# A change to a kernel

A Trainium2 kernel in raw Bass. Each change is traced through the code before it is run; then its result is given, and at the end why.

## The kernel

This version passes the check below. Parts that the changes do not touch are left out, as marked.

~~~python
from contextlib import ExitStack
import concourse.bass as bass
from concourse import mybir
P = 128
D = 256
K = 20
G = 4
GE = G * P
EPS = 1e-5
FAR = 1 << 24
MSG = D + 1
KA = K + 1
ROW = D + 1 + KA + 1
PS0, NA0 = D + 1, ROW - 1
HC = D + 1
BN = 6
KM = BN * KA
RES = P // BN
QN = RES * BN
SG = 16
ST = SG // G
UN = 4
# ... lines 23 to 28 left out
I32 = mybir.dt.int32
U32 = mybir.dt.uint32
U8 = mybir.dt.uint8
ENG = mybir.EngineType
class Chain:
    def __init__(self, eng, sem):
        self.eng, self.sem, self.done, self.taken = eng, sem, 0, 0
# ... lines 36 to 45 left out
def at(a, i, n=1, step=1):
# ... lines 47 to 53 left out
def gnn_program(nc, io, V, E, EP):
# ... lines 55 to 57 left out
    ET = E // EP
# ... lines 59 to 63 left out
    NBK = -(-V // BN)
    LO = 32
    HI = -(-(NT * P) // (BN * LO))
    BP = HI * LO
    NS = -(-((E + P * NBK) // P) // (SG * UN)) * UN
    TE = NS * SG
    BLK = E // P + 1
    MP = -(-TE // P)
    TM = MP * P
# ... lines 73 to 78 left out
    SPARE = max(MASKW, NA + G * MSG)
    assert E == EP * ET and ET == SL * SC and GP <= P and EP <= P and NB <= P
    with ExitStack() as ctx:
        def sb(name, shape, dt=F32):
            return ctx.enter_context(nc.sbuf_tensor(name, shape, dt))
        def sem(name):
            return ctx.enter_context(nc.semaphore(name))
        erec_dram = nc.dram_tensor("erec_dram", [BLK * P, 2], F32).ap()
        tile_dram = nc.dram_tensor("tile_dram", [TM], I32).ap()
        tilef_dram = nc.dram_tensor("tilef_dram", [2, TM], F32).ap()
        first_dram = nc.dram_tensor("first_dram", [2, BP], F32).ap()
        sums_of_dram = nc.dram_tensor("sums_of_dram", [BP * BN], F32).ap()
        m_dram = nc.dram_tensor("m_dram", [NT * P, KA * HC], F32).ap()
# ... lines 92 to 99 left out
        ps = ctx.enter_context(nc.psum_tensor("ps", [P, 8, 512], F32))
        arena_n = sb("arena_n", [P, max(2 * NA, SPARE + P + 14 * NB + 1 + 8 * SC)])
        arena_r = sb("arena_r", [P, 6 * ET])
# ... lines 103 to 119 left out
        before = arena_n[:, SPARE:SPARE + P]
# ... lines 121 to 140 left out
        scan, prod = [c(ET)[0:EP] for _ in range(2)], [c(ET)[0:EP] for _ in range(2)]
        lo_f, hi_f = scan
        lohi_i = prod[0].bitcast(I32)
        recs = arena_r[0:EP, 0:4 * ET]
        erecs = arena_r[0:EP, 4 * ET:6 * ET]
# ... lines 146 to 162 stand in the diff
        whh_t = c(2 * 3 * D)
        c = cutter(arena_e)
        dst_i, src_i = c(ET)[0:EP].bitcast(I32), c(ET)[0:EP].bitcast(I32)
        w_f, dloc = c(ET)[0:EP], c(ET)[0:EP]
# ... lines 167 to 174 left out
        row_of = c(2, NX)[0:1].bitcast(I32)
        left = c(2, NX)
        w0_t, wt, tr2, row, wk = c(2 * D), c(2, ROW), c(2, D), c(ROW), c(3, 2, D)
        c = cutter(arena_e)
# ... lines 179 to 191 stand in the diff
        xf, xr = [[c(D) for _ in range(2)] for _ in range(2)]
        cat, tr4, cat_t, rz, bih_r, bhh_r, bcr_r = c(2 * D), c(4 * P), c(4 * P), c(2 * D), c(3 * D), c(3 * D), c(D)
# ... lines 194 to 212 left out
        oh = sb("oh", [P, 4, GE + 32])
# ... lines 214 to 216 left out
        digit_i, digit_f = sb("digit_i", [P, 2], I32), sb("digit_f", [P, 2])
        idxq = sb("idxq", [P, 4, G], I32)
        idxs = sb("idxs", [P, UN, SG], I32)
# ... lines 220 to 226 stand in the diff
        gap = sb("gap", [P, 1])
        block_of, node_of = sb("block_of", [P, MP], I32), sb("node_of", [P, MP])
# ... lines 229 to 235 left out
        st = sb("st", [P, 16])
        junk = sb("junk", [P, 2, HC])
        y_sb, x1_sb = junk[:, 0, 0:D], junk[:, 1, 0:D]
        lgx = sb("lgx", [P, 2, SG])
        mrow, mold = sb("mrow", [P, 2]), sb("mold", [P, 2])
        mgs, mks, dif, fac, fack = (sb(n, [P, 1]) for n in ("mgs", "mks", "dif", "fac", "fack"))
        var, std, rstd = sb("var", [P, 2, SG]), sb("std", [P, 2, SG]), sb("rstd", [P, 2, SG])
        s_in, s_wt, s_w0, s_x = sem("edges_loaded"), sem("weights_loaded"), sem("w0_loaded"), sem("x_loaded")
# ... lines 244 to 255 left out
        s_rowld, s_recs = sem("rows_and_left_loaded"), sem("records_loaded")
# ... lines 257 to 273 left out
        n_pjt, n_pjts, n_m, n_ma, n_md, n_nb, n_m0, n_m1 = (sem("n_" + n) for n in (
            "pj_turned", "pj_turned_sbuf", "m_rows", "m_rows_act", "m_rows_dve", "m_last_row",
            "m_low_stored", "m_high_stored"))
        e_feat = [[sem(f"e_rows{u}{q}") for q in range(ST)] for u in range(2)]
        e_mld = [sem(f"e_m_loaded{q}") for q in range(ST)]
        e_idx, e_oh, e_a, e_t, e_at, e_h, e_sq, e_sd, e_rs, e_hg, e_clip = (sem("e_" + n) for n in (
            "indices", "onehots", "products", "turned", "turned_sbuf", "linear", "squares", "deviation", "rstd",
            "scaled", "clipped"))
        e_x, e_t1, e_mr, e_e1, e_t2, e_ohx = (sem("e_" + n) for n in (
            "logits", "logits_t", "row_max", "exponentials", "exponentials_t", "weighted_onehots"))
        e_pk, e_pc, e_ps = (sem("e_" + n) for n in (
            "kron_summed", "context_summed", "rows_of_tiles"))
        e_cm, e_t3, e_dif, e_exc, e_t4, e_cx, e_k2, e_acc = (sem("e_" + n) for n in (
# ... lines 287 to 293 stand in the diff
            "turned_sbuf", "gates", "sigmoid", "candidate", "tanh"))
        f_var2, f_std2 = sem("f_last_variances"), sem("f_last_deviations")
        f_var, f_std, f_cat, f_ct, f_cts, f_lin, f_out, f_st = (sem("f_" + n) for n in (
            "variance", "deviation", "features", "features_t", "features_t_sbuf", "linear", "result", "stored"))
# ... lines 298 to 300 left out
        def last_loop(engine, body, before=None, after=None):
# ... lines 302 to 316 left out
        def tiles_of(engine, order, g, n):
            _, v = nc.values_load_multi_w_load_instructions(
                tile_of[0:1, order, bass.ds(g, n)], engines=[engine], min_val=0, max_val=NT - 1,
                skip_runtime_bounds_check_because="the map is clamped to the last tile")
            return v
        def first_rows(order, g, n):
            _, v = nc.values_load_multi_w_load_instructions(
                row_of[0:1, order, bass.ds(g, n)], engines=[ENG.SP], min_val=0, max_val=E,
                skip_runtime_bounds_check_because="the rows are clamped to the edges' number")
# ... lines 326 to 333 left out
        def past(engine, sem, n):
            if not isinstance(n, int) or n > 0:
                engine.wait_ge(sem, n)
        def own(a):
            return a[:, 0:4 * (GE // 4 + BN)].rearrange("p (s x) -> p s x", s=ST)[:, :, 0:GE // 4].rearrange(
                "p s (j y) -> p s j y", j=G)[:, :, :, 0:BN]
        def own_rows(a):
# ... lines 341 to 350 stand in the diff
            return it * UN + k // ST, (k // ST) % UN, k % ST
        block = ctx.enter_context(nc.Block())
        @block.sync
        def _(sp):
            sp.dma_start(dst_i, io["dst"].rearrange("(p t) -> p t", p=EP)).then_inc(s_in, 16)
            sp.dma_start(next_i[0:EP - 1, :], io["dst"].rearrange("(p t) -> p t", p=EP)[1:EP, 0:1],
                         allow_slow_non_contiguous=True).then_inc(s_next, 16)
            sp.dma_start(src_i, io["src"].rearrange("(p t) -> p t", p=EP)).then_inc(s_in, 16)
            sp.dma_start(w_f, io["edge_weight"].rearrange("(p t) -> p t", p=EP)).then_inc(s_in, 16)
            def map_edge_tiles():
                sp.wait_ge(s_tmap, 1)
                sp.dma_start(tile_dram.rearrange("(p m) -> p m", p=P), trow_i).then_inc(s_tmapst, 16)
# ... lines 363 to 374 left out
            for k in range(2):
# ... lines 376 to 378 left out
                for i in range(2):
                    sp.dma_start(map_dram[2 * k + i].rearrange("(c p) -> p c", c=4), tmap_i[0:GP, 2 * k + i, :],
                                 allow_slow_non_contiguous=True).then_inc(s_mapst, 16)
                sp.dma_start(left_dram[k].rearrange("(c p) -> p c", c=4), left_f[0:GP, k, :],
                             allow_slow_non_contiguous=True).then_inc(s_mapst, 16)
# ... lines 384 to 392 left out
            sp.dma_start(sums_row[:, 0, :], sums_of_dram[0:NT * P].rearrange("(t p) -> p t", p=P),
                         allow_slow_non_contiguous=True).then_inc(s_tmapld, 16)
# ... lines 395 to 397 left out
            xv = x_all.rearrange("p (t c) -> p t c", c=MSG)
            sp.dma_start(xv[:, 0:NT - 1, 0:D],
                         io["x"][0:(NT - 1) * P, :].rearrange("(t p) d -> p t d", p=P)).then_inc(s_x, 16)
            sp.wait_ge(s_xclr, 1)
# ... lines 402 to 414 stand in the diff
                sp.wait_ge(s_recs, 64 * it + HEAD)
                for u in range(4):
                    sp.dma_start(at(rec_all, it * 4 + u, 16, 16),
                                 rec_dram[bass.ds(start[u], GE), :].rearrange("(p j) f -> p (j f)", p=P)
# ... lines 419 to 421 left out
            def load_messages(g, start, u):
                sp.wait_ge(a_sum, nth(g - 4, HEAD))
                sp.dma_start(msgs[:, u].rearrange("p j c -> p (j c)"),
                             msg_dram[bass.ds(start, GE), :].rearrange("(p j) c -> p (j c)", p=P)).then_inc(a_in[u], 16)
# ... lines 426 to 430 left out
            m_rows = m_dram.rearrange("n (a c) -> (n a) c", c=HC)
# ... lines 432 to 459 left out
            def store_sums(g, u):
                sp.wait_ge(e_acc, g + 1)
# ... lines 462 to 477 stand in the diff
            with sp.Fori(1, NS // UN) as it:
                load_m(it)
            store_sums(NS - 3, NS - 3)
            store_sums(NS - 2, NS - 2)
# ... lines 482 to 488 stand in the diff
            for dst, name in ((gln_b, "g_ln"), (bln_b, "beta_ln"), (gc_b, "gc"), (bc_b, "betac")):
                sp.dma_start(dst, io["L1_gnn_" + name].partition_broadcast(P)).then_inc(f_w, 16)
            for dst, name in ((bih_r, "b_ih"), (bhh_r, "b_hh"), (bcr_r, "bc")):
                sp.dma_start(dst[0:1, :], io["L1_gnn_" + name].unsqueeze(0)).then_inc(f_w, 16)
            def load_x1(t, q):
                sp.dma_start(xf[q], rows(x1_dram, t)).then_inc(f_x, 16)
            def store(t, n=P):
                sp.wait_ge(f_out, nth(t))
                sp.dma_start(rows(io["out"], t, n), outb[0:n, :]).then_inc(f_st, 16)
# ... lines 498 to 511 left out
        def _(pool):
# ... lines 513 to 590 left out
            with pool.If(nc.values_load(moved_i[0:1, 0:1], engines=[ENG.Pool], min_val=0, max_val=E,
                                        skip_runtime_bounds_check_because="a count of edges") > 0):
# ... lines 593 to 638 left out
            def gather_rows(it):
                for u in range(UN):
                    g = it * UN + u
                    pool.wait_ge(e_idx, g + 1)
                    for i in range(SG):
                        if i % G == 0:
                            past(pool, e_pc, (g - UN) * SG + i + G)
                            past(pool, e_a, (g - 2) * ST + i // G + 1)
                            pool.sem_inc(e_gate, 1)
# ... lines 648 to 652 left out
            with pool.Fori(1, NS // UN) as it:
                gather_rows(it)
            for u in range(2):
# ... lines 656 to 662 stand in the diff
            for t in range(NT):
                if t >= 2:
# ... lines 665 to 670 left out
        def _(act):
            step = Chain(act, act_steps)
            act.wait_ge(s_wzero, 1)
            L1 = "L1_gnn_"
            act.dma_start(bk_b[:, :], io[L1 + "bk"].partition_broadcast(P)).then_inc(s_wt, 16)
# ... lines 676 to 682 stand in the diff
            act.wait_ge(s_wzero, 2)
            for u in range(K // 2):
                lo = 32 * (u % 4)
                act.dma_start(wk[lo:lo + K, u // 4, :, :],
                              io[L1 + "Wk"][2 * u * K:2 * (u + 1) * K, :].rearrange("(h k) d -> k h d", h=2)).then_inc(s_wt, 16)
            with nc.allow_non_contiguous_dma("columns of weights"):
                act.dma_start(wt[:, :, 0:D], io[L1 + "Wn"].rearrange("(c p) d -> p c d", p=P)).then_inc(s_wt, 16)
                act.dma_start(wt[:, :, D:D + 1], io[L1 + "We"][0:D, :].rearrange("(c p) d -> p c d", p=P)).then_inc(s_wt, 16)
                act.dma_start(wt[:, :, PS0:PS0 + K], io[L1 + "Wp"].rearrange("(c p) d -> p c d", p=P)).then_inc(s_wt, 16)
                act.dma_start(wt[:, :, ROW - 1:ROW], io[L1 + "We"][D:2 * D, :].rearrange("(c p) d -> p c d", p=P)).then_inc(s_wt, 16)
            act.dma_start(tr2, io["L0_gnn_W"].rearrange("(c p) d -> p c d", p=P)).then_inc(s_w0, 16)
# ... lines 694 to 700 left out
            def weigh(it):
                for u in range(4):
                    g, q = it * 4 + u, u % 2
                    act.wait_ge(m_oht, nth(g, HEAD))
                    nc.scalar.activation(oh_t[:, q, :], ps[:, q, :], ACT.Copy).then_inc(m_ohts, 1)
                    if not is_zero(it):
                        act.wait_ge(m_out[u], 16 * G * it)
                    for j in range(G):
                        act.wait_ge(m_x, nth(g * 4 + j))
                        nc.scalar.activation(msgs[:, u, j, 0:D], ps[:, 2 + j, 0:D], ACT.Copy,
                                             scale=recq[:, u, 4 * j + 2:4 * j + 3]).then_inc(m_msg, 1)
            weigh(0)
            with act.Fori(1, NG // 4) as it:
                weigh(it)
            def m_part(t, u):
# ... lines 716 to 722 stand in the diff
                nc.scalar.activation(pj_t[:, :], ps[:, 4, 0:P], ACT.Copy).then_inc(n_pjts, 1)
            def node_functions(t, m):
                for h in range(2):
                    act.wait_ge(n_t, nth(t * 2 + h))
                    nc.scalar.activation(tr2[:, h, :], ps[:, h, 0:D], ACT.Copy).then_inc(n_ts, 1)
                    if h == 0:
# ... lines 729 to 732 left out
                        nc.scalar.activation(st[:, 8:9], st[:, 7:8], ACT.Sqrt, bias=eps_c[:, :]).then_inc(n_std, 1)
# ... lines 734 to 747 left out
            act.sem_inc(n_hv, HEAD)
# ... lines 749 to 754 left out
                m_part(NT - 1, u)
            def evacuate(q):
# ... lines 757 to 778 stand in the diff
                nc.scalar.activation(e1, ps[:, 6, 0:P], ACT.Exp, scale=-1.0, bias=mrow[:, b:b + 1]).then_inc(e_e1, 1)
            def slot_exponentials(g, b):
# ... lines 781 to 785 left out
            def context_rows(g):
                act.wait_ge(e_pc, (g + 1) * SG)
                past(act, e_k2, g)
                nc.scalar.activation(ps_c, ps[:, 5, 0:MSG], ACT.Copy).then_inc(e_ps, 1)
            def kron_rows(g):
                act.wait_ge(e_pk, (g + 1) * SG)
                past(act, e_k2, g)
                nc.scalar.activation(ps_k, ps[:, 4, 0:MSG], ACT.Copy).then_inc(e_ps, 1)
            def edge_functions(it):
                for k in range(UN * ST):
                    main, turned, before = quad(it, k - 2), quad(it, k - 1), None
                    if main is not None:
                        g, u, s = main
                        before = quad(it, k - 2 - ST)
                    if before is not None and s == 0:
# ... lines 801 to 811 stand in the diff
                            kron_rows(g - 2)
                        exponentials(g - 1, (u - 1) % 2)
                    if before is not None and s == 2:
# ... lines 815 to 855 left out
        def _(dve):
            step = Chain(dve, dve_steps)
            def move(out, src):
                return nc.vector.tensor_scalar(out, src, 1.0, None, ALU.mult)
# ... lines 860 to 1035 left out
            dve.wait_ge(s_wt, 16 * 22)
# ... lines 1037 to 1039 left out
            for c in range(6):
                step(nc.vector.tensor_reduce(st[:, c:c + 1], wk[:, c // 2, c % 2, :], AX_X, ALU.add))
            step(nc.vector.tensor_reduce(st[:, 6:7], bk_b[:, :], AX_X, ALU.add))
            step(ts(st[:, 0:7], st[:, 0:7], 1.0 / D, None, ALU.mult))
            for c in range(6):
# ... lines 1045 to 1061 stand in the diff
                ts(local, local, node_of[:, m:m + 1], None, ALU.subtract).then_inc(s_local, 1)
            def turned_sources(m):
                n = turned_tiles(m)
                dve.wait_ge(s_tturn, m + 1)
                nc.vector.tensor_copy(src_of[:, m:TE:MP], ps[:, 2 + m % 2, 0:n]).then_inc(s_tsrc, 1)
# ... lines 1067 to 1108 left out
            with dve.Fori(0, NG // 4) as it:
                step.loop(held, it, 4)
                nt = tiles_of(ENG.DVE, 1, it * 4, 4)
                for u in range(4):
# ... lines 1113 to 1119 left out
                    tt(at(agg_all, nt[u], D, MSG), at(agg_all, nt[u], D, MSG), ps[:, q, 0:D], ALU.add).then_inc(a_add, 1)
            step.loop_ended(held, NG // 4, 4)
            def norm_stats(src, out):
                nc.vector.bn_stats(st[:, 0:6], src)
                dve.drain()
                nc.vector.bn_aggr(st[:, 6:8], st[:, 0:6]).then_inc(out, 1)
            def normalize(out, src, deviation, i):
                dve.wait_ge(deviation, i)
                step(nc.vector.reciprocal(st[:, 9:10], st[:, 8:9]))
# ... lines 1129 to 1147 stand in the diff
                    last_row(t, m)
                    m_part(m, 1)
                dve.wait_ge(n_lin, nth(t))
                step(stt(out=y_sb[:, :], in0=ps[:, 2, 0:D], scalar=0.0, in1=at(x_all, t, D, MSG),
# ... lines 1152 to 1190 left out
            dve.wait_ge(n_st, 32 * NT)
            step(nc.vector.memset(oh[:, :, :], 0.0))
            step(nc.vector.memset(ohx[:, :, :], 0.0))
# ... lines 1194 to 1200 stand in the diff
            step(nc.vector.memset(acc[:, :, :], 0.0))
            every = arena_r[:, 0:2 * TE].bitcast(I32)
            def take_indices(g, u):
                nc.vector.tensor_copy(idxs[:, u, :], every[:, bass.ds(g * SG, SG)]).then_inc(e_idx, 1)
            def onehots(g, u):
                past(dve, e_pk, (g - 3) * SG)
                tt(own(oh[:, u, :]),
                   local_of[:, bass.ds(g * SG, SG)].rearrange("p (s j) -> p s j", s=ST).unsqueeze(3).broadcast_to([P, ST, G, BN]),
                   iota[:, 0:BN].unsqueeze(1).unsqueeze(1).broadcast_to([P, ST, G, BN]), ALU.is_equal).then_inc(e_oh, 1)
            def products(q, it):
# ... lines 1211 to 1214 left out
                past(dve, e_t, n - 1)
                tt(prods[:, s % 2, :].rearrange("p (j n a) -> p j n a", j=G, n=BN),
# ... lines 1217 to 1231 stand in the diff
                   own(oh[:, u, :]), ALU.mult).then_inc(e_x, 1)
            def row_max(g, u):
                dve.wait_ge(e_t1, g + 1)
                nc.vector.tensor_reduce(mrow[:, u % 2:u % 2 + 1], ps[:, 6, 0:P], AX_X, ALU.min).then_inc(e_mr, 1)
            def weighted_onehots(g, u):
                dve.wait_ge(e_t2, g + 1)
                past(dve, e_pc, (g - 1) * SG)
                tt(own(ohx[:, u % 2, :]), own_rows(ps[:, 7, 0:P]), own(oh[:, u, :]), ALU.mult).then_inc(e_ohx, 1)
# ... lines 1240 to 1258 left out
            def add_slots(g, b, rounds):
# ... lines 1260 to 1262 left out
                step(stt(out=acc[0:QN, b, 0:MSG], in0=acc[0:QN, 1 - b, 0:MSG], scalar=at(keep[0:QN, :], g),
                         in1=ps[0:QN, 6, P:P + MSG], op0=ALU.mult, op1=ALU.add))
                stt(out=acc[0:QN, b, MSG:2 * MSG], in0=acc[0:QN, 1 - b, MSG:2 * MSG], scalar=fack[0:QN, :],
                    in1=ps[0:QN, 7, P:P + MSG], op0=ALU.mult, op1=ALU.add).then_inc(e_acc, 1)
            def clipped(g, u, s):
# ... lines 1268 to 1275 stand in the diff
                dve.wait_ge(e_sd, g + 1)
                past(dve, e_clip, (g - 1) * SG)
                nc.vector.reciprocal(rstd[:, u % 2, :], std[:, u % 2, :]).then_inc(e_rs, 1)
            def edge_stages(it):
                for k in range(UN * ST):
                    here, main, before, before2 = (quad(it, k - d) for d in (0, 2, 2 + ST, 2 + 2 * ST))
# ... lines 1282 to 1284 left out
                    if main is not None:
                        g, u, s = main
                        v = (u - 1) % UN
# ... lines 1288 to 1300 stand in the diff
                        clipped(g - 1, v, s)
                        if s == 1:
                            weighted_onehots(g - 1, v)
                            if before2 is not None:
# ... lines 1305 to 1387 left out
        def _(pe):
# ... lines 1389 to 1474 left out
            with pe.Fori(0, NG // 4) as it:
                for u in range(4):
# ... lines 1477 to 1479 left out
                    for j in range(G):
                        ins = mm(ps[:, q, 0:D], oh[:, q, j * P:(j + 1) * P], msgs[:, u, j, 0:D],
# ... lines 1482 to 1499 left out
            def node_products(t, m):
                pe.wait_ge(n_agg, nth(t))
                for c in range(2):
                    ins = turn(ps[:, 0, c * P:(c + 1) * P], y_sb[:, c * P:(c + 1) * P])
# ... lines 1504 to 1507 left out
                for c in range(2):
                    ins = mm(ps[:, 2, 0:D], tr2[:, 0, c * P:(c + 1) * P], w0_t[:, c * D:(c + 1) * D],
# ... lines 1510 to 1516 left out
                for c in range(2):
                    ins = turn(ps[:, 1, c * P:(c + 1) * P], x1_sb[:, c * P:(c + 1) * P])
# ... lines 1519 to 1525 left out
                for c in range(2):
                    ins = mm(ps[:, 3, 0:ROW], tr2[:, 1, c * P:(c + 1) * P], wt[:, c, :],
# ... lines 1528 to 1540 left out
            def turn_products(q):
                g, u, s = q
                n = g * ST + s
                pe.wait_ge(e_a, n + 1)
                past(pe, e_at, n)
# ... lines 1546 to 1574 stand in the diff
                    pe.wait_ge(e_ohx, g + 1)
                    past(pe, e_ps, 2 * g - 1)
                for j in range(G):
                    i = s * G + j
                    mm(ps[32 * j:32 * (j + 1), 5, 0:MSG], ohx[:, u % 2, 32 * i:32 * (i + 1)], feat[:, u, i, 0:MSG],
                       start=(s == 0), stop=(s == ST - 1)).then_inc(e_pc, 1)
            def turn_logits(g):
                pe.wait_ge(e_x, g + 1)
                past(pe, e_exc, g)
                turn(ps[:, 6, 0:P], lgm).then_inc(e_t1, 1)
            def turn_exponentials(g):
                pe.wait_ge(e_e1, g + 1)
                past(pe, e_cx, g)
                turn(ps[:, 7, 0:P], e1).then_inc(e_t2, 1)
            def turn_slot_logits(g):
# ... lines 1590 to 1598 stand in the diff
                    pe.wait_ge(e_e1, g + 2)
                    pe.wait_ge(e_ohx, g + 2)
                pe.wait_ge(e_cx, g + 1)
                pe.wait_ge(e_ps, 2 * g + 2)
                mm(ps[0:QN, 6, P:P + MSG], cb[:, 0:QN], ps_k, start=True, stop=True)
                mm(ps[0:QN, 7, P:P + MSG], cx[:, 0:QN], ps_c, start=True, stop=True).then_inc(e_k2, 1)
            def edge_products(it):
                for k in range(UN * ST):
                    turned, main, before, before2 = (quad(it, k - d) for d in (1, 2, 2 + ST, 2 + 2 * ST))
                    if main is not None:
                        g, u, s = main
# ... lines 1610 to 1624 stand in the diff
                        sum_kron(g - 1, v, s - 1)
                        if s == 1:
                            turn_exponentials(g - 1)
                            if before2 is not None:
                                sum_slots(g - 2, True)
                        if s == 2:
                            turn_slot_logits(g - 1)
# ... lines 1632 to 1638 stand in the diff
            pe.wait_ge(n_md, 5 * NT)
            edge_products(0)
            with pe.Fori(1, NS // UN) as it:
# ... lines 1642 to 1653 left out
            for b in range(6):
                for r in range(4):
                    c, o = divmod((b % 3) * 4 + r, 6)
                    ins = turn(ps[:, b, r * P:(r + 1) * P], raw_w[:, 6 * (b // 3) + o, c * P:(c + 1) * P])
                ins.then_inc(f_wp, 1)
            pe.wait_ge(f_ws, 6)
            def gates(out, lo, n, parts):
# ... lines 1661 to 1666 left out
                for i, (_, w, x) in enumerate(both):
                    for c in range(2):
                        ins = mm(out, tr4[:, (x + c) * P:(x + c + 1) * P], w[:, c * 3 * D + lo:c * 3 * D + lo + n],
                                 start=False, stop=(i == len(both) - 1 and c == 1))
                return ins
            def gate_products(t, q):
# ... lines 1673 to 1676 left out
                for c in range(2):
                    ins = turn(ps[:, 0, (2 + c) * P:(3 + c) * P], xf[q][:, c * P:(c + 1) * P])
# ... lines 1679 to 1683 left out
            def last_products(t, q):
# ... lines 1685 to 1687 left out
                for c in range(4):
                    ins = turn(ps[:, 3, c * P:(c + 1) * P], cat[:, c * P:(c + 1) * P])
# ... lines 1690 to 1693 left out
                for c in range(4):
                    ins = mm(out, cat_t[:, c * P:(c + 1) * P], wc[:, c, :], start=False, stop=(c == 3))
# ... lines 1696 to 1701 left out
def kernel(**inputs):
# ... lines 1703 to 1707 left out
    arrays, io = {}, {}
# ... lines 1709 to 1711 left out
        io[name] = nc.dram_tensor("in_" + name, a.shape, _mybir.dt.from_np(a.dtype), kind="ExternalInput").ap()
    V, E = inputs["x"].shape[0], inputs["src"].shape[0]
# ... lines 1714 to 1717 left out
~~~

## The check

Each version is built for the chip and then run in the instruction-level simulator with its race detector on. The run must end, and the outputs must be finite and agree with the reference within bounds. A version can fail by a data race, a semaphore race, a deadlock, NaN or inf, wrong values, a read of memory that it has not written, or a refusal by the build. The simulator fills memory that was never written with NaN and refuses most reads of bytes that still belong to an earlier tile.

## Change 1, to the kernel above

~~~diff
--- before.py
+++ after.py
@@ -146,17 +146,17 @@
         falls = erecs[:, 0:ET]
         c = cutter(arena_r)
         src_of, local_of = c(TE).bitcast(I32), c(TE)
-        bucket_row = local_of[0:1, :]
-        m_at = c(TE)[0:1]
-        m_row = c(TE // G)[0:1].bitcast(I32)
-        mark = arena_r[:, 3 * TE + TE // G:]
+        m_row = c(TE)[0:1].bitcast(I32)
+        mark = arena_r[:, 3 * TE:]
         c = cutter(mark)
         oh_t = c(2, GE)
         c = cutter(mark)
         block_recs = c(4, P, 2)
         c = cutter(mark)
         acc = c(2, 2 * MSG)
-        assert 3 * TE + TE // G + 4 * MSG <= 6 * ET
+        e1, cm, cb, cx, ex_c = [c(P) for _ in range(5)]
+        nb_col = c(2, SG)
+        assert 3 * TE + 4 * MSG + 5 * P + 2 * SG <= 6 * ET
         rec_all = agg_all[:, 0:NX * 16]
         c = cutter(arena_r)
         raw_w, wih_t, wc = c(12, D), c(2 * 3 * D), c(4, D)
@@ -179,13 +179,12 @@
         m_st = c(KA, HC)
         assert KA * HC <= 4 * G * MSG + 4 * NX
         c = cutter(arena_n)
-        feat, m_flat = c(UN, SG, ROW), c(SG * HC)
-        m_ring = m_flat.rearrange("p (i c) -> p i c", i=SG)
-        prods, prods_t = c(2, G * KM), c(2, 4 * P)
-        lgm, e1, cm, cb, cx, ex_c = [c(P) for _ in range(6)]
+        feat, m_ring = c(UN, SG, ROW), c(SG, HC)
+        prods, prods_t = c(2, G * KM), c(ST, 4 * P)
+        lgm = c(P)
         hrow = arena_n[:, 0:2 * NA]
         c = cutter(arena_e)
-        hgb = c(2, SG, MSG + 1)
+        hgb = c(2, SG, MSG)
         ps_k, ps_c = c(MSG), c(MSG)
         c = cutter(arena_e)
         gln_b, bln_b, gc_b, bc_b, ctx_f, wa, wb, ya, yb, outb = [c(D) for _ in range(10)]
@@ -220,7 +219,7 @@
         sloc_i = sb("sloc_i", [P, G], I32)
         wt_b = sb("wt_b", [1, ROW])
         bk_b = sb("bk_b", [P, D])
-        gkx = sb("gkx", [P, HC])
+        gkx = sb("gkx", [P, D])
         pj4, pj_t = sb("pj4", [P, 4, 32]), sb("pj_t", [P, P])
         slot_of, keep = sb("slot_of", [P, NS]), sb("keep", [P, NS])
         sel, n_of = sb("sel", [P, P]), sb("n_of", [1, P])
@@ -287,7 +286,7 @@
             "slot_logits", "slot_logits_t", "differences", "slot_exponentials", "slot_exponentials_t",
             "slot_weights", "slots_summed", "slots_added"))
         e_hist = [sem(f"e_sums_stored{q}") for q in range(2)]
-        e_gate = sem("e_gate")
+        e_gate, e_nb, e_nc = sem("e_gate"), sem("e_node_logits"), sem("e_node_columns")
         f_h = [sem(f"f_sums{q}") for q in range(2)]
         f_w, f_wp, f_ws, f_x, f_pre, f_t, f_ts, f_gate, f_sig, f_n0, f_tanh = (sem("f_" + n) for n in (
             "weights_loaded", "weights_turned", "weights_turned_sbuf", "x1_loaded", "context", "turned",
@@ -341,10 +340,13 @@
             return a.rearrange("p (j y) -> p j y", j=G)[:, :, 0:ST * BN].rearrange("p j (s n) -> p s j n", s=ST)
         def turned_tiles(m):
             return (TE - 1 - m) // MP + 1
-        def bank_of(i):
-            return 2 if i == SG - 1 else 1 + i % 3
-        def last_in_bank(i):
-            return {0: 4, 1: 2, 2: 4, SG - 1: 2}.get(i, 3)
+        SP2 = SG // 2
+        def bank_of(u, pair):
+            return 1 + (u * SP2 + pair) % 3
+        def last_in_bank(u, pair):
+            p = u * SP2 + pair
+            return {0: 2, 1: 2, 2: 5}.get(p, 3)
+        NBC = P + MSG
         def quad(it, k):
             if isinstance(it, int) and it * UN * ST + k < 0:
                 return None
@@ -402,13 +404,11 @@
             sp.dma_start(xv[0:VL, NT - 1, 0:D], io["x"][(NT - 1) * P:V, :]).then_inc(s_x, 16)
             sp.wait_ge(s_order, 1)
             sp.wait_ge(s_tailst, 48)
-            sp.dma_start(bucket_row, tilef_dram[0:1, 0:TE]).then_inc(s_rowld, 16)
-            sp.dma_start(m_row, tile_dram[0:TE].rearrange("(q j) -> j q", j=G)[0:1, :],
-                         allow_slow_non_contiguous=True).then_inc(s_rowld, 16)
+            sp.dma_start(m_row, tile_dram[0:TE].unsqueeze(0)).then_inc(s_rowld, 16)
             for k in range(2):
                 sp.dma_start(row_of[:, k, :], map_dram[2 * k + 1:2 * k + 2, :]).then_inc(s_rowld, 16)
                 sp.dma_start(left[:, k, :], left_dram[k].partition_broadcast(P)).then_inc(s_rowld, 16)
-            sp.wait_ge(s_rowld, 96)
+            sp.wait_ge(s_rowld, 80)
             sp.sem_inc(s_recs, HEAD)
             with sp.Fori(0, GP) as it:
                 start = first_rows(0, it * 4, 4)
@@ -462,16 +462,17 @@
                 sp.sem_inc(e_gate, 1)
                 sp.dma_start(hist_dram[bass.ds(g * QN, QN), :], acc[0:QN, u % 2, :]).then_inc(e_hist[u % 2], 16)
             def load_m(it):
-                _, row_m = nc.values_load_multi_w_load_instructions(
-                    m_row[0:1, bass.ds(it * (UN * ST), UN * ST)], engines=[ENG.SP], min_val=0, max_val=KM * (NBK - 1),
-                    skip_runtime_bounds_check_because="the buckets are clamped to their number")
                 for u in range(UN):
+                    _, row_m = nc.values_load_multi_w_load_instructions(
+                        m_row[0:1, bass.ds(it * (UN * SG) + u * SG, SG)], engines=[ENG.SP], min_val=0, max_val=KM * (NBK - 1),
+                        skip_runtime_bounds_check_because="the buckets are clamped to their number")
                     for s in range(ST):
-                        past(sp, e_h, it * (UN * SG) + (u * SG + (s + 1) * G - SG))
+                        past(sp, e_h, it * (UN * SP2) + (u * SP2 + 2 * s + 2 - SP2))
                         sp.sem_inc(e_gate, 1)
-                        sp.dma_start(m_ring[0:KM, s * G:(s + 1) * G, :],
-                                     m_rows[bass.ds(row_m[u * ST + s], G * KM), :].rearrange("(j p) c -> p j c", j=G)
-                                     ).then_inc(e_mld[s], 16)
+                        past(sp, e_nc, it * (UN * ST) + (u * ST + s + 1 - ST))
+                        sp.sem_inc(e_gate, 1)
+                        for i in range(s * G, (s + 1) * G):
+                            sp.dma_start(m_ring[0:KM, i, :], m_rows[bass.ds(row_m[i], KM), :]).then_inc(e_mld[s], 16)
                     if not is_zero(it) or u == 3:
                         store_sums(it * UN + (u - 3), u - 3)
             load_m(0)
@@ -482,7 +483,7 @@
             sp.wait_ge(e_hist[0], 16 * (NS // 2))
             sp.wait_ge(e_hist[1], 16 * (NS // 2 - 1))
             for q in range(ST):
-                sp.wait_ge(e_mld[q], 16 * NS)
+                sp.wait_ge(e_mld[q], 16 * G * NS)
             sp.dma_start(raw_w[:, 0:6, :], io["L1_gnn_W_ih"].rearrange("(a p) d -> p a d", p=P)).then_inc(f_w, 16)
             sp.dma_start(raw_w[:, 6:12, :], io["L1_gnn_W_hh"].rearrange("(a p) d -> p a d", p=P)).then_inc(f_w, 16)
             sp.dma_start(wc, io["L1_gnn_Wc"].rearrange("(a p) d -> p a d", p=P)).then_inc(f_w, 16)
@@ -656,7 +657,7 @@
                 for q in range(ST):
                     pool.wait_ge(e_feat[u][q], 16 * G * (NS // 2))
             for q in range(ST):
-                pool.wait_ge(e_mld[q], 16 * NS)
+                pool.wait_ge(e_mld[q], 16 * G * NS)
             pool.wait_ge(e_hist[0], 16 * (NS // 2))
             pool.wait_ge(e_hist[1], 16 * (NS // 2 - 1))
             pool.wait_ge(e_acc, NS - 1)
@@ -676,7 +677,7 @@
             act.dma_start(wt_b[:, 0:D], io[L1 + "bn"].unsqueeze(0)).then_inc(s_wt, 16)
             act.dma_start(wt_b[:, D:D + 1], io[L1 + "be"].unsqueeze(0)).then_inc(s_wt, 16)
             act.dma_start(wt_b[:, PS0:PS0 + K], io[L1 + "bp"].unsqueeze(0)).then_inc(s_wt, 16)
-            act.dma_start(gkx[:, 1:HC], io[L1 + "gk"].partition_broadcast(P)).then_inc(s_wt, 16)
+            act.dma_start(gkx[:, :], io[L1 + "gk"].partition_broadcast(P)).then_inc(s_wt, 16)
             for dst, name in ((betak_b, "betak"), (gp_b, "gp"), (betap_b, "betap")):
                 act.dma_start(dst[:, :], io[L1 + name].partition_broadcast(P)).then_inc(s_wt, 16)
             act.wait_ge(s_order, 1)
@@ -716,7 +717,7 @@
                 act.wait_ge(n_m, 10 * t + (u + 1))
                 if not is_zero(t):
                     act.wait_ge(n_m0 if u < 5 else n_m1, 16 * t)
-                nc.scalar.activation(m_st[:, 2 * u:2 * u + 2, 1:HC], ps[:, 4 + u % 4, :].rearrange("p (h d) -> p h d", h=2),
+                nc.scalar.activation(m_st[:, 2 * u:2 * u + 2, 0:D], ps[:, 4 + u % 4, :].rearrange("p (h d) -> p h d", h=2),
                                      ACT.Copy).then_inc(n_ma, 1)
             def turned_copies(t):
                 act.wait_ge(n_pjt, t + 1)
@@ -757,22 +758,31 @@
                 g, u, s = q
                 n = g * ST + s
                 act.wait_ge(e_t, n + 1)
-                past(act, e_h, (n - 1) * G)
-                nc.scalar.activation(prods_t[0:KM, s % 2, :], ps[0:KM, 0, :], ACT.Copy).then_inc(e_at, 1)
-            def square(q, j):
+                past(act, e_h, (n - 1) * 2)
+                if s == 0:
+                    past(act, e_nb, g)
+                nc.scalar.activation(prods_t[0:KM, s, :], ps[0:KM, 0, :], ACT.Copy).then_inc(e_at, 1)
+            def square(q, h):
                 g, u, s = q
-                i = s * G + j
-                t = g * SG + i
-                act.wait_ge(e_h, t + 1)
-                past(act, e_sq, t - 1)
-                if i == 0:
+                pair = 2 * s + h
+                act.wait_ge(e_h, g * SP2 + pair + 1)
+                if pair == 0:
                     past(act, e_sd, g - 1)
-                nc.scalar.activation(junk[:, i % 2, 0:D], ps[:, bank_of(i), 1:HC], ACT.Square, scale=1.0 / 16,
-                                     accum_out=var[:, u % 2, i:i + 1]).then_inc(e_sq, 1)
+                for j in range(2):
+                    i = 2 * pair + j
+                    past(act, e_sq, g * SG + (i - 1))
+                    nc.scalar.activation(junk[:, j, 0:D], ps[:, bank_of(u, pair), j * D:(j + 1) * D], ACT.Square,
+                                         scale=1.0 / 16, accum_out=var[:, u % 2, i:i + 1]).then_inc(e_sq, 1)
             def deviations(g, b):
                 act.wait_ge(e_sq, (g + 1) * SG)
                 past(act, e_rs, g - 1)
                 nc.scalar.activation(std[:, b, :], var[:, b, :], ACT.Sqrt, bias=eps_c[:, :]).then_inc(e_sd, 1)
+            def node_columns(q):
+                g, u, s = q
+                act.wait_ge(e_mld[s], 16 * G * (g + 1))
+                past(act, e_nb, g - 1)
+                nc.scalar.activation(nb_col[0:KM, u % 2, s * G:(s + 1) * G], m_ring[0:KM, s * G:(s + 1) * G, D],
+                                     ACT.Copy).then_inc(e_nc, 1)
             def exponentials(g, b):
                 act.wait_ge(e_mr, g + 1)
                 past(act, e_t2, g)
@@ -801,11 +811,11 @@
                         deviations(g - 1, (u - 1) % 2)
                     if main is not None:
                         square(main, 0)
+                        node_columns(main)
                     if turned is not None:
                         evacuate(turned)
                     if main is not None:
-                        for j in range(1, G):
-                            square(main, j)
+                        square(main, 1)
                     if before is not None and s == 0:
                         if quad(it, k - 2 - 2 * ST) is not None:
                             context_rows(g - 2)
@@ -1045,17 +1055,10 @@
                 step(ts(wk[:, c // 2, c % 2, :], wk[:, c // 2, c % 2, :], st[:, c:c + 1], None, ALU.subtract))
             step(ts(bk_b[:, :], bk_b[:, :], st[:, 6:7], None, ALU.subtract))
             step(ts(nbetak_b[:, :], betak_b[:, :], -1.0, None, ALU.mult))
-            step(nc.vector.memset(gkx[:, 0:1], 1.0))
             step(nc.vector.memset(pj4[:, :, :], 0.0))
             def onehot(out, local):
                 return tt(grouped(out), iota_g, over_nodes(local), ALU.is_equal)
-            dve.wait_ge(s_rowld, 96)
-            bucket = bucket_row.rearrange("o (q j) -> o q j", j=G)
-            m_quad = m_at.rearrange("o (q j) -> o q j", j=G)
-            step(tt(m_quad, bucket, bucket[:, :, 0:1].broadcast_to([1, TE // G, G]), ALU.subtract))
-            for s in range(ST):
-                at_s = m_at.rearrange("o (g s j) -> o s g j", s=ST, j=G)[:, s]
-                step(ts(at_s.bitcast(I32), at_s, float(HC), float(s * G * HC), ALU.mult, ALU.add))
+            dve.wait_ge(s_rowld, 80)
             def local_nodes(m):
                 dve.wait_ge(s_tload[m % 4], 16 * (m // 4 + 1))
                 local = block_recs[:, m % 4, :, 1]
@@ -1129,19 +1132,19 @@
                 return ts(out, src, st[:, 6:7], st[:, 9:10], ALU.subtract, ALU.mult)
             dve.wait_ge(a_add, nth(NG - 1, HEAD))
             dve.wait_ge(s_x, 32)
-            step(nc.vector.memset(m_st[:, 0:K, 0:1], 0.0))
-            step(nc.vector.tensor_copy(m_st[:, K, 1:HC], bk_b[:, :]))
+            step(nc.vector.memset(m_st[:, 0:K, D:HC], 0.0))
+            step(nc.vector.tensor_copy(m_st[:, K, 0:D], bk_b[:, :]))
             dve.wait_ge(s_tmapld, 16 * (BN + 3))
             step(nc.vector.tensor_copy(sums_i[:, :], sums_row[:, 0, :]))
             def m_part(t, u):
                 dve.wait_ge(n_m, 10 * t + (u + 1))
                 if not is_zero(t):
                     dve.wait_ge(n_m0 if u < 5 else n_m1, 16 * t)
-                move(m_st[:, 2 * u:2 * u + 2, 1:HC], ps[:, 4 + u % 4, :].rearrange("p (h d) -> p h d", h=2)).then_inc(n_md, 1)
+                move(m_st[:, 2 * u:2 * u + 2, 0:D], ps[:, 4 + u % 4, :].rearrange("p (h d) -> p h d", h=2)).then_inc(n_md, 1)
             def last_row(t, m):
                 if not is_zero(m):
                     dve.wait_ge(n_m1, 16 * m)
-                move(m_st[:, K, 0:1], st[:, 12:13]).then_inc(n_nb, 1)
+                move(m_st[:, K, D:HC], st[:, 12:13]).then_inc(n_nb, 1)
             def node_stage(t, m):
                 move(y_sb[:, :], at(agg_all, t, D, MSG)).then_inc(n_agg, 1)
                 if m is not None:
@@ -1194,7 +1197,7 @@
             step(nc.vector.memset(lgm, 0.0))
             dve.wait_ge(n_m0, 16 * NT)
             dve.wait_ge(n_m1, 16 * NT)
-            step(nc.vector.memset(hgb[:, :, :, HC:HC + 1], 1.0))
+            step(nc.vector.memset(hgb[:, :, :, D:MSG], 1.0))
             step(nc.vector.memset(mold[:, :], 0.0))
             dve.wait_ge(s_tsrc, MP)
             dve.wait_ge(s_tloc, MP)
@@ -1217,15 +1220,17 @@
                    feat[:, u, s * G:(s + 1) * G, PS0:PS0 + KA].unsqueeze(2).broadcast_to([P, G, BN, KA]),
                    oh[:, u, s * P:(s + 1) * P].rearrange("p (j y) -> p j y", j=G)[:, :, s * BN:(s + 1) * BN]
                    .unsqueeze(3).broadcast_to([P, G, BN, KA]), ALU.mult).then_inc(e_a, 1)
-            def scaled(q, j):
+            def scaled(q, h):
                 g, u, s = q
-                i = s * G + j
-                dve.wait_ge(e_sq, g * SG + (i + 1))
-                past(dve, e_pk, (g - 2) * SG + (i + 1))
-                tt(hgb[:, u % 2, i, 0:HC], ps[:, bank_of(i), 0:HC], gkx[:, :], ALU.mult).then_inc(e_hg, 1)
+                pair = 2 * s + h
+                i = 2 * pair
+                dve.wait_ge(e_sq, g * SG + (i + 2))
+                past(dve, e_pk, (g - 2) * SG + (i + 2))
+                tt(hgb[:, u % 2, i:i + 2, 0:D], ps[:, bank_of(u, pair), :].rearrange("p (j d) -> p j d", j=2),
+                   gkx[:, :].unsqueeze(1).broadcast_to([P, 2, D]), ALU.mult).then_inc(e_hg, 1)
             def logits(g, u):
-                dve.wait_ge(e_hg, (g + 1) * SG)
-                step(tt(lgx[:, 0, :], feat[:, u, :, NA0], hgb[:, u % 2, :, 0], ALU.add))
+                dve.wait_ge(e_nb, g + 1)
+                step(tt(lgx[:, 0, :], feat[:, u, :, NA0], ps[:, 7, NBC:NBC + SG], ALU.add))
                 step(ts(lgx[:, 1, :], lgx[:, 0, :], 0.0, None, ALU.min))
                 past(dve, e_t1, g)
                 tt(own_rows(lgm), lgx[:, 1, :].rearrange("p (s j) -> p s j", s=ST).unsqueeze(3).broadcast_to([P, ST, G, BN]),
@@ -1268,8 +1273,8 @@
                 dve.wait_ge(e_rs, g + 1)
                 for j in range(G):
                     i = s * G + j
-                    h = hgb[:, u % 2, i, 1:HC]
-                    dve.wait_ge(e_hg, g * SG + (i + 1))
+                    h = hgb[:, u % 2, i, 0:D]
+                    dve.wait_ge(e_hg, g * SP2 + (i // 2 + 1))
                     stt(out=h, in0=h, scalar=rstd[:, u % 2, i:i + 1], in1=nbetak_b[:, :],
                         op0=ALU.mult, op1=ALU.max).then_inc(e_clip, 1)
             def reciprocals(g, u):
@@ -1288,13 +1293,11 @@
                         if before is not None and s == 0:
                             logits(g - 1, v)
                         scaled(main, 0)
-                        scaled(main, 1)
                     products(here, it)
                     if before is not None and s == 0:
                         row_max(g - 1, v)
                     if main is not None:
-                        scaled(main, 2)
-                        scaled(main, 3)
+                        scaled(main, 1)
                     if before is not None:
                         if s == 0:
                             reciprocals(g - 1, v)
@@ -1546,29 +1549,32 @@
                 for j in range(G):
                     ins = turn(ps[0:KM, 0, j * P:(j + 1) * P], prods[:, s % 2, j * KM:(j + 1) * KM])
                 ins.then_inc(e_t, 1)
-            def m_places(q, n):
+            def linear(q, h):
                 g, u, s = q
-                _, v = nc.values_load_multi_w_load_instructions(
-                    m_at.bitcast(I32)[0:1, bass.ds(g * SG + s * G, n * G)], engines=[ENG.PE], min_val=0, max_val=(SG - 1) * HC,
-                    skip_runtime_bounds_check_because="consecutive tiles are at most one bucket apart")
-                return [None] * (s * G) + list(v)
-            def linear(q, j, place):
-                g, u, s = q
-                i = s * G + j
-                t = g * SG + i
-                if j == 0:
+                pair = 2 * s + h
+                if h == 0:
                     pe.wait_ge(e_at, g * ST + s + 1)
-                    pe.wait_ge(e_mld[s], 16 * (g + 1))
-                past(pe, e_hg, t - last_in_bank(i) + 1)
-                mm(ps[:, bank_of(i), 0:HC], prods_t[0:KM, s % 2, j * P:(j + 1) * P],
-                   m_flat[0:KM, bass.ds(place[i], HC)], start=True, stop=True).then_inc(e_h, 1)
+                    pe.wait_ge(e_mld[s], 16 * G * (g + 1))
+                past(pe, e_hg, g * SP2 + (pair - last_in_bank(u, pair) + 1))
+                for j in range(2):
+                    i = 2 * pair + j
+                    ins = mm(ps[:, bank_of(u, pair), j * D:(j + 1) * D], prods_t[0:KM, s, (i % G) * P:(i % G + 1) * P],
+                             m_ring[0:KM, i, 0:D], start=True, stop=True)
+                ins.then_inc(e_h, 1)
+            def node_logits(g, g_par):
+                past(pe, e_x, g)
+                pe.wait_ge(e_nc, (g + 1) * ST)
+                for i in range(SG):
+                    ins = mm(ps[:, 7, NBC + i:NBC + i + 1], prods_t[0:KM, i // G, (i % G) * P:(i % G + 1) * P],
+                             nb_col[0:KM, g_par, i:i + 1], start=True, stop=True)
+                ins.then_inc(e_nb, 1)
             def sum_kron(g, u, s):
                 if s == 0:
                     past(pe, e_ps, 2 * g)
                 for j in range(G):
                     i = s * G + j
                     pe.wait_ge(e_clip, g * SG + (i + 1))
-                    mm(ps[32 * j:32 * (j + 1), 4, 0:MSG], oh[:, u, 32 * i:32 * (i + 1)], hgb[:, u % 2, i, 1:1 + MSG],
+                    mm(ps[32 * j:32 * (j + 1), 4, 0:MSG], oh[:, u, 32 * i:32 * (i + 1)], hgb[:, u % 2, i, 0:MSG],
                        start=(s == 0), stop=(s == ST - 1)).then_inc(e_pk, 1)
             def sum_context(g, u, s):
                 if s == 0:
@@ -1590,9 +1596,11 @@
                 pe.wait_ge(e_cm, g + 1)
                 past(pe, e_acc, g)
                 turn(ps[0:QN, 6, 0:P], cm[:, 0:QN]).then_inc(e_t3, 1)
-            def turn_slot_exponentials(g):
+            def turn_slot_exponentials(g, after_nodes=None):
+                past(pe, e_acc, g)
+                if after_nodes is not None:
+                    node_logits(g + 1, after_nodes % 2)
                 pe.wait_ge(e_exc, g + 1)
-                past(pe, e_acc, g)
                 nc.tensor.transpose(ps[:, 7, 0:QN], ex_c[0:QN, :], ident[0:QN, 0:QN]).then_inc(e_t4, 1)
             def sum_slots(g, next_too):
                 if next_too:
@@ -1610,15 +1618,13 @@
                         v = (u - 1) % UN
                         if before is not None and s == 0:
                             turn_logits(g - 1)
-                        if s == 0 or k == 0:
-                            place = m_places(main, ST - s)
-                        linear(main, 0, place)
-                        linear(main, 1, place)
+                        linear(main, 0)
                     if turned is not None:
                         turn_products(turned)
                     if main is not None:
-                        linear(main, 2, place)
-                        linear(main, 3, place)
+                        linear(main, 1)
+                    if main is not None and before is None and s == ST - 1:
+                        node_logits(g, u % 2)
                     if before is not None and s == 0 and before2 is not None:
                         sum_kron(g - 2, (u - 2) % UN, ST - 1)
                     if before is not None and s > 0:
@@ -1632,7 +1638,7 @@
                             sum_context(g - 1, v, 0)
                             sum_context(g - 1, v, 1)
                         if s == 3:
-                            turn_slot_exponentials(g - 1)
+                            turn_slot_exponentials(g - 1, u)
                             sum_context(g - 1, v, 2)
                             sum_context(g - 1, v, 3)
             pe.wait_ge(n_ma, 5 * NT)
~~~

### Trace

1. The hunks, in order.
- Arenas: `bucket_row` and `m_at` go. `m_row` becomes TE wide at 2·TE, and `mark` starts at 3·TE. `e1, cm, cb, cx, ex_c` and a new `nb_col` follow `acc` in `arena_r`.
- `arena_n`: `m_ring` is `c(SG, HC)`, `prods_t` has four slots, `lgm` stays. `hgb` loses a column, and `gkx` is D wide.
- Semaphores `e_nb`, `e_nc`; `bank_of(u, pair)`, `last_in_bank`, `NBC` = 128+257 = 385.
- SP: `s_rowld` total 80; `load_m` issues one DMA per tile; `e_mld` totals are 16·G·NS (SP and Pool).
- ACT: `gkx` load, `m_st` columns 0:D, `evacuate`, paired `square`, `node_columns`.
- DVE: `m_at` arithmetic goes; `m_st` column D; paired `scaled`; `logits` reads bank 7; `clipped`.
- PE: paired `linear`, new `node_logits`, `sum_kron` columns 0:MSG, `turn_slot_exponentials`.

2. Space. The `arena_r` need is asserted: 3·TE + 1028 + 640 + 32. `E`, `V` and `EP` are not printed, so its value cannot be formed. In `arena_n`, before: feat 17856 + ring 4112 + prods 1008 + prods_t 1024 + six by 128 = 24768 floats. After: 17856 + 4112 + 1008 + 2048 + 128 = 25152. That is 384 floats more; `NA` is left out, so the room cannot be read. This stays a small open risk.

3. Does the new placement collide with earlier tenants? `oh_t` takes 2·512 = 1024 and `block_recs` 1024 floats from `mark`; `e1` starts at 1028, past both. Later tenants are `raw_w`, `wih_t`, `wc` and `whh_t`. SP loads `raw_w` and `wc` after all of `e_hist`, hence after `add_slots(NS-2)`, and `wih_t` and `whh_t` are made from `raw_w`. That needs `sum_slots`, which waits for `e_ps` from ACT, whose queue is strict FIFO; the last `node_columns` stands earlier on it. `e1` and `cx` are consumed on the same chain. Closed.

4. Row loads. One `m_row` DMA plus four others give 5·16 = 80; SP and DVE wait 80. `tile_dram[0:TE].unsqueeze(0)` matches [1, TE]. Each `ds(it*64+u*16, 16)` loads one group's 16 rows, and the old PE code made equally wide loads for every group. Each tile now has its own KM = 126 rows, so `m_at` is no longer needed.

5. Can SP overwrite the ring early? For (g, s) it waits `e_h` ≥ (g-1)·8+2s+2 and `e_nc` ≥ (g-1)·4+s+1. With g=1, s=0 these are 2 and 1: both pairs of quad (0,0) multiplied, and its node column copied. Those are the only two ring readers. Four DMAs share `e_mld[s]`, but the readers wait for the whole 64·(g+1), and the next four start only after `linear` passed that wait. An intermediate count therefore cannot meet a wait.

6. Banks. p = u·8+pair runs 0..31 in a loop trip. p=0 uses bank 1, last used by p=30 of the previous trip: distance 2. p=1: bank 2, by 31: 2. p=2: bank 3, by 29: 5. Otherwise 3. The table `{0: 2, 1: 2, 2: 5}` agrees. PE waits `e_hg` ≥ n−last+1, with one increment per pair. `scaled` waits `e_sq` for both tiles, so ACT and DVE do not read one bank together. Two 256-column outputs fill exactly 512 columns; each is a single start/stop matmul, so the second one's clearing of written bits costs no data (the Trainium skill's PSUM page: bits are cleared, not data).

7. Columns. `m_st` now holds message columns 0:256 and the node logit at 256. ACT and DVE `m_part`, the zero memset, the `bk_b` row and `last_row` all moved. `linear` reads 0:D, and `node_columns` reads D. `hgb[..., D:MSG]` is 1, and `sum_kron` takes 0:257, so the order seen by `acc` is unchanged. `scaled` has one PSUM input [P,2,256] and a broadcast `gkx`, which is legal.

8. `prods_t` is read late by `node_logits`. Can it be overwritten? `evacuate` at s=0 waits `e_nb` ≥ g, so the logits of g−1 are finished; slots 1..3 follow on ACT. For linear reads, `(n-1)*2` covers quads through n−2, which include n−4. `nb_col` has two halves and waits `e_nb` ≥ g−1. `node_logits` waits `e_nc` ≥ 4(g+1); the `e_at` wait for s=3 stands earlier on PE in `linear`. Its writers are all covered.

9. Does that wait close a cycle? In the step with main (g,3), ACT runs `square(main,0)`, `node_columns(main)`, then `evacuate` of (g+1,0), which needs `e_nb` = g+1, then `square(main,1)`. PE runs `linear(main,0)`, `turn_products(g+1,0)`, `linear(main,1)` (needs `e_hg` ≥ 8g+5, which is pair 4, from the prior step), `sum_kron(g-1,v,2)` (clipped in DVE step s=2), and `past(e_acc, g-1)`, already required by `turn_slot_logits` at s=2. Then comes `node_logits(g)`, whose `e_nc` was given before ACT's wait. Nothing there needs `square(main,1)`. No cycle.

10. First and last trips. g=0: k=5 has main (0,3) and before None, so `node_logits(0,0)` is called by its own line. g=1: through `turn_slot_exponentials(0, 1)`. Last: k=15 of the final trip has main (NS-1,1), so node logits reach NS−2, and `logits(NS-2)` needs `e_nb` ≥ NS−1: met. The tail is left out; the default `after_nodes=None` fits a call with no further group. SP's last loads need `e_h` and `e_nc` of group NS−2 only, which exist.

11. Bank 7 is the riskiest place. Does `node_logits(g)` write while DVE reads the bank? Readers before it: `logits(g-1)`, closed by `past(e_x, g)`; `weighted_onehots(g-1)`, by the `e_ohx` wait in `sum_context` at s=2; the slot weights of g−2, by `past(e_cx)` in `turn_exponentials(g-1)`; `add_slots(g-2)`, by `past(e_acc, g-1)`, which the change puts first. Columns 385:401 are below 512.

12. Does `logits(g)` read bank 7 while PE writes the slot transpose of g−1 there? The transpose follows `node_logits(g)`, so `e_nb` alone does not order it. `turn_exponentials(g)` waits `e_cx` ≥ g, and DVE's `weighted_onehots(g)` waits for that turn. The slot weights of g−1 must therefore precede `weighted_onehots(g)`. The printed s=0 body holds none of them, which puts them at s=3, before `logits(g)` on the FIFO queue and after `e_t4`. This assumes DVE writes `cx`; its lines are left out. The next bank 7 writer, `turn_exponentials(g)`, waits `e_e1`, which comes from `e_mr`, from `e_t1`, from `e_x`.

13. Weighing. No printed line shows a fault. Ranked risks are an unseen `arena_n` or assert limit, then the bank 7 order if the unseen `cx` line stood elsewhere, then stale counts in unseen tails. The riskiest new access is the bank 7 read in `logits`, closed by `e_nb` together with DVE's earlier `e_t4` wait. The forecast is that the version passes.

Verdict before the run: it passes the check (chance of passing: 72 in 100).

### Result

The version passed the check. It also gave the right result on a Trainium2 chip.

## Why change 1 passed

A near version failed with a data race:

~~~text
PsumBankConflict: PSUM bank conflict (core 0): DVE READ(ps) and the earlier PE WRITE(ps) both use PSUM bank 7, partitions 0-31, and nothing orders them: the earlier instruction is PE instruction #7004 and engine DVE is only synchronized with PE instructions through #6998.
Prior Instruction I-7822 :  PE Matmult out=[dt.float32@ps_set+3980:[[4096, 128], [1, 1]]] in=[dt.float32@arena_n_set+20939:[[25186, 126], [1, 1]], dt.float32@arena_n_set+23360:[[25186, 126], [1, 128]]] start_tensor_calc=True stop_tensor_calc=True tile_size=(128, 128) tile_position=(0, 0) 
[cut]
~~~

From that version to this one (the hunks that bear on the fault; 7 others are left out):

~~~diff
--- before.py
+++ after.py
@@ -1546,16 +1559,14 @@
                 for j in range(2):
                     i = 2 * pair + j
-                    ins = mm(ps[:, bank_of(u, pair), j * D:(j + 1) * D], prods_t[0:KM, s % 2, (i % G) * P:(i % G + 1) * P],
+                    ins = mm(ps[:, bank_of(u, pair), j * D:(j + 1) * D], prods_t[0:KM, s, (i % G) * P:(i % G + 1) * P],
                              m_ring[0:KM, i, 0:D], start=True, stop=True)
                 ins.then_inc(e_h, 1)
-            def node_logits(q):
-                g, u, s = q
-                if s == 0:
-                    past(pe, e_x, g)
-                for i in range(s * G, (s + 1) * G):
-                    ins = mm(ps[:, 7, NBC + i:NBC + i + 1], prods_t[0:KM, s % 2, (i % G) * P:(i % G + 1) * P],
-                             m_ring[0:KM, i, D:HC], start=True, stop=True)
-                if s == ST - 1:
-                    ins.then_inc(e_nb, 1)
+            def node_logits(g, g_par):
+                past(pe, e_x, g)
+                pe.wait_ge(e_nc, (g + 1) * ST)
+                for i in range(SG):
+                    ins = mm(ps[:, 7, NBC + i:NBC + i + 1], prods_t[0:KM, i // G, (i % G) * P:(i % G + 1) * P],
+                             nb_col[0:KM, g_par, i:i + 1], start=True, stop=True)
+                ins.then_inc(e_nb, 1)
             def sum_kron(g, u, s):
                 if s == 0:
@@ -1586,7 +1597,9 @@
                 past(pe, e_acc, g)
                 turn(ps[0:QN, 6, 0:P], cm[:, 0:QN]).then_inc(e_t3, 1)
-            def turn_slot_exponentials(g):
+            def turn_slot_exponentials(g, after_nodes=None):
+                past(pe, e_acc, g)
+                if after_nodes is not None:
+                    node_logits(g + 1, after_nodes % 2)
                 pe.wait_ge(e_exc, g + 1)
-                past(pe, e_acc, g)
                 nc.tensor.transpose(ps[:, 7, 0:QN], ex_c[0:QN, :], ident[0:QN, 0:QN]).then_inc(e_t4, 1)
             def sum_slots(g, next_too):
@@ -1607,9 +1620,10 @@
                             turn_logits(g - 1)
                         linear(main, 0)
-                        node_logits(main)
                     if turned is not None:
                         turn_products(turned)
                     if main is not None:
                         linear(main, 1)
+                    if main is not None and before is None and s == ST - 1:
+                        node_logits(g, u % 2)
                     if before is not None and s == 0 and before2 is not None:
                         sum_kron(g - 2, (u - 2) % UN, ST - 1)
@@ -1625,5 +1639,5 @@
                             sum_context(g - 1, v, 1)
                         if s == 3:
-                            turn_slot_exponentials(g - 1)
+                            turn_slot_exponentials(g - 1, u)
                             sum_context(g - 1, v, 2)
                             sum_context(g - 1, v, 3)
~~~

The riskiest place is PSUM bank 7. `node_logits` writes columns 385 to 400 of this bank, which DVE also reads. From group 1 on, this version issues all sixteen matmuls inside `turn_slot_exponentials(g - 1, u)`, at s = 3 of main group g. It does so after `past(pe, e_acc, g)`, called with g−1, and after `sum_context(g - 1, v, 0)` at s = 2 has waited `pe.wait_ge(e_ohx, g + 1)`. Those two waits cover `add_slots(g-2)` and `weighted_onehots(g-1)`.

The near version called `node_logits(main)` after `linear(main, 0)` at every s and waited only `past(pe, e_x, g)`, at s = 0. In the message, 3980 − 7·512 = 396 = NBC + 11, so the write is tile 11, issued at s = 2, before the `e_ohx` wait there and before the s = 3 wait. The DVE operand is not shown. The reader is likely `weighted_onehots(0)` at group 1, where no `sum_slots` has run. From group 2, `sum_slots(g - 2, True)` already waits `e_ohx`, which leaves `add_slots(g-2)`.

The message sets the rule: two engines on one bank need an order. The PSUM page agrees, counting per bank and quadrant, disjoint columns included. The near version on the chip: not run.

The trace in hindsight. The forecast was right. Step 11 decided it: it names the readers of bank 7 and the `e_x`, `e_ohx`, `e_cx` and `e_acc` waits, including the two that come too late for the near version's writes at s = 2: `e_ohx` in group 1 and `e_acc` from group 2. Steps 2, 10 and 12 rested on left-out lines: the arena limits, the tail, and the place of the slot weights on DVE. The pass settles the build limits; the near version's message prints a row of 25186 floats for `arena_n`, against the 25152 counted in step 2. The pass in the simulator and the right result on the chip also answer the doubts about the tail and the order in step 12, without showing their lines.

To carry over. When small matmuls are put into spare columns of a PSUM bank in use, list every other engine's access, read or write, to that bank in the quadrants written and find, before the new write on the PE queue, a wait that covers each, or a wait of that other engine that puts its access after the write; disjoint columns do not help.
